# Bias accumulation moved to the end of each PSUM group, next-pass input loads moved to the scalar queue, vector setup reordered

A Trainium2 kernel in raw Bass, reviewed for correctness before it was run.

## The reference

~~~python
import numpy as np
import jax
import jax.numpy as jnp
def _softmax(x, axis=-1):
    return jax.nn.softmax(x, axis=axis)
def _gelu(x):
    return jax.nn.gelu(x, approximate=True)
def _silu(x):
    return jax.nn.silu(x)
def _sigmoid(x):
    return jax.nn.sigmoid(x)
def _layernorm(x, axis=-1, eps=1e-05):
    m = jnp.mean(x, axis=axis, keepdims=True)
    v = jnp.var(x, axis=axis, keepdims=True)
    return (x - m) / jnp.sqrt(v + eps)
def _scatter_add(tgt, idx, src, axis=0):
    return tgt.at[idx].add(src)
def _segment_sum(src, seg, n):
    return jax.ops.segment_sum(src, seg, n)
kernel_name = 'mk_cond_resid_d1_seqx_r4_9cdeb0'
def setup_inputs(seed: int=0):
    np.random.seed(seed)
    _w = jnp.asarray
    def _rec_inputs():
        import jax
        import jax.numpy as jnp
        _rk = jax.random.key(seed)
        x = -0.0003929 + 0.9999 * jax.random.normal(jax.random.fold_in(_rk, 1), (64, 64, 256), jnp.float32)
        _lenS = 64 - jax.random.randint(jax.random.fold_in(_rk, 7), (64,), 0, max(1, 64 // 4) + 1, jnp.int32)
        _lenS2 = 64 - jax.random.randint(jax.random.fold_in(_rk, 8), (64,), 0, max(1, 64 // 4) + 1, jnp.int32)
        itok_B_0_63 = jax.random.randint(jax.random.fold_in(_rk, 11), (64,), 0, 64, jnp.int32)
        return (x, itok_B_0_63)
    x, itok_B_0_63 = _rec_inputs()
    def _L0_cond_setup():
        import jax, jax.numpy as jnp
        import numpy as np
        NUM_CATEGORIES = 64
        INPUT_DIM = 256
        HIDDEN_DIM = 256
        B = 64
        S = 64
        key = jax.random.key(seed)
        kx, kc, kw = jax.random.split(key, 3)
        x = jax.random.normal(kx, (B, S, INPUT_DIM), dtype=jnp.float32)
        cat_ids = jax.random.randint(kc, (B,), 0, NUM_CATEGORIES, dtype=jnp.int32)
        W = 0.02 * jax.random.normal(kw, (NUM_CATEGORIES, INPUT_DIM, HIDDEN_DIM), dtype=jnp.float32)
        b = jnp.zeros((NUM_CATEGORIES, HIDDEN_DIM), dtype=jnp.float32)
        return {'x': x, 'cat_ids': cat_ids, 'W': W, 'b': b}
    _L0_cond_all = _L0_cond_setup()
    _L0_cond_in = {k: v for k, v in _L0_cond_all.items() if k in ('W', 'b')}
    del _L0_cond_all
    return {'x': x, 'itok_B_0_63': itok_B_0_63, 'L0_cond_W': _L0_cond_in['W'], 'L0_cond_b': _L0_cond_in['b']}
def reference(x, itok_B_0_63, L0_cond_W, L0_cond_b):
    import jax
    import jax.numpy as jnp
    def _L0_cond_ref(x, cat_ids, W, b):
        import jax, jax.numpy as jnp
        import numpy as np
        NUM_CATEGORIES = 64
        INPUT_DIM = 256
        HIDDEN_DIM = 256
        B = 64
        S = 64
        selected_W = W[cat_ids]
        selected_b = b[cat_ids]
        out = jnp.einsum('bsd,bdh->bsh', x, selected_W) + selected_b[:, None, :]
        return out
    x = x + _L0_cond_ref(x, itok_B_0_63, L0_cond_W, L0_cond_b)
    return x
_drawn_inputs = setup_inputs
def setup_inputs(seed=0):
    import zlib
    import numpy as np
    out = dict(_drawn_inputs(seed))
    spreads = {'L0_cond_b': (0.0, 0.1)}
    factors = {}
    for name, (base, spread) in spreads.items():
        noise = np.random.default_rng([zlib.crc32(name.encode()), seed]).standard_normal(out[name].shape)
        drawn = base * np.exp(spread * noise) if base else spread * noise
        out[name] = jnp.asarray(drawn.astype(out[name].dtype))
    for name, factor in factors.items():
        out[name] = (out[name] * factor).astype(out[name].dtype)
    return out
~~~

## The kernel before

This version passed the check below.

~~~python
import concourse.bass as bass
from concourse import mybir
from contextlib import ExitStack
def conditional_residual(nc, x, cat_ids, w, bias, out):
    f32, bf16, i32 = mybir.dt.float32, mybir.dt.bfloat16, mybir.dt.int32
    ALU = mybir.AluOpType
    ACT = mybir.ActivationFunctionType
    P = 128
    B, S, D = x.shape
    C, _, H = w.shape
    E = D // P
    PAIR = P // S
    TILES = 2
    G = PAIR * TILES
    GROUPS = B // G
    RING = 4
    PASSES = GROUPS // RING
    SLOTS = 2
    PARTS = 3
    BAND = 32
    BANDS = B // BAND
    x_dram = x.rearrange("(g t b) s d -> g (b s) t d", t=TILES, b=PAIR)
    out_dram = out.rearrange("(g t b) s d -> g (b s) t d", t=TILES, b=PAIR)
    w_dram = w.rearrange("c (p e) h -> c p (e h)", e=E)
    with ExitStack() as ctx:
        def sb(name, shape, dt):
            return ctx.enter_context(nc.sbuf_tensor(name, shape, dt))
        def ps(name, shape, dt):
            return ctx.enter_context(nc.psum_tensor(name, shape, dt))
        def sem(name):
            return ctx.enter_context(nc.semaphore(name))
        w_sb = sb("w_sb", [P, C * E * H], f32)
        w_ring = sb("w_ring", [P, SLOTS, G, E, H], f32)
        x_sb = sb("x_sb", [P, RING, TILES, D], f32)
        xt_sb = sb("xt_sb", [P, RING, TILES, E, P], f32)
        out_sb = sb("out_sb", [P, RING, TILES, H], f32)
        ids_all = sb("ids_all", [C, B], i32)
        ids_col = sb("ids_col", [B, 1], i32)
        first_row = sb("first_row", [1, B], i32)
        after = sb("after", [B, B], f32)
        earlier = sb("earlier", [B, B], f32)
        repeats = sb("repeats", [B, B], bf16)
        ones_col = sb("ones_col", [B, 1], bf16)
        category = sb("category", [C, 1], f32)
        off_diagonal = sb("off_diagonal", [P, P], f32)
        ident = sb("ident", [P, P], f32)
        table = sb("table", [C, H], f32)
        has_category = sb("has_category", [C, BANDS, PARTS, BAND], f32)
        rest = sb("rest", [PARTS * BAND, BANDS, H], f32)
        low = sb("low", [PARTS * BAND, BANDS, H], f32)
        mid = sb("mid", [PARTS * BAND, BANDS, H], bf16)
        bias_parts = sb("bias_parts", [PARTS * BAND, BANDS, H], bf16)
        off_band = sb("off_band", [PARTS * BAND, BAND], f32)
        own_rows = sb("own_rows", [PARTS * BAND, BAND, S], bf16)
        xt_ps = [ps(f"xt_ps{n}", [P, TILES, E, P], f32) for n in range(SLOTS)]
        out_ps = [ps(f"out_ps{n}", [P, TILES, H], f32) for n in range(RING)]
        count_ps = ps("count_ps", [1, 512], f32)
        gather_ps = ps("gather_ps", [PARTS * BAND, BANDS, H], f32)
        ids_loaded = sem("ids_loaded")
        ids_col_loaded = sem("ids_col_loaded")
        table_loaded = sem("table_loaded")
        after_made = sem("after_made")
        off_diagonal_made = sem("off_diagonal_made")
        off_band_made = sem("off_band_made")
        category_made = sem("category_made")
        earlier_made = sem("earlier_made")
        ident_made = sem("ident_made")
        own_rows_made = sem("own_rows_made")
        repeats_made = sem("repeats_made")
        counted = sem("counted")
        first_made = sem("first_made")
        has_category_made = sem("has_category_made")
        bias_gathered = sem("bias_gathered")
        split_step = sem("split_step")
        bias_split = sem("bias_split")
        x_loaded = [sem(f"x_loaded{k}") for k in range(RING)]
        w_loaded = [sem(f"w_loaded{n}") for n in range(RING * G)]
        w_copied = [sem("w_copied_by_act"), sem("w_copied_by_dve")]
        transposed = sem("transposed")
        xt_ready = sem("xt_ready")
        multiplied = sem("multiplied")
        added = sem("added")
        stored = [sem(f"stored{k}") for k in range(RING)]
        block = ctx.enter_context(nc.Block())
        def passes(eng, ahead, finish):
            def one(i, first, last):
                for k in range(RING):
                    if k < RING - 1:
                        ahead(i, k + 1, first)
                    elif not last:
                        ahead(i + 1, 0, False)
                    finish(i, k, first)
            ahead(0, 0, True)
            one(0, True, False)
            with eng.Fori(1, PASSES - 1) as i:
                one(i, False, False)
            one(PASSES - 1, False, True)
        def values(eng, row, start, n, top):
            return nc.values_load_multi_w_load_instructions(
                row[0:1, bass.ds(start, n)], engines=[eng.engine], min_val=0, max_val=top,
                skip_runtime_bounds_check_because="category numbers are below C by the reference's contract")[1]
        def slot(cat):
            return w_sb[:, bass.ds(cat * (E * H), E * H)]
        def copy_weights(eng, copy, mine, i, k, first):
            cats = values(eng, ids_all, (i * RING + k) * G, G, C - 1)
            if not (first and k < SLOTS):
                eng.wait_ge(multiplied, i * RING + k - SLOTS + 1)
            for n in range(G):
                eng.wait_ge(w_loaded[k * G + n], 16 * (i + 1))
                if n % 2 == mine:
                    copy(w_ring[:, k % SLOTS, n].rearrange("p e h -> p (e h)"), slot(cats[n])).then_inc(w_copied[mine], 1)
        @block.sync
        def _(sp):
            sp.dma_start(ids_all[:, :], cat_ids.rearrange("(o b) -> o b", o=1).to_broadcast([C, B])).then_inc(ids_loaded, 16)
            sp.dma_start(ids_col[:, :], cat_ids.rearrange("(b o) -> b o", o=1)).then_inc(ids_col_loaded, 16)
            for k in range(1, RING):
                sp.dma_start(x_sb[:, k], x_dram[k]).then_inc(x_loaded[k], 16)
            def load_weights(k, n, cat, **cond):
                sp.dma_start(slot(cat), w_dram[bass.ds(cat, 1)].rearrange("c p f -> (c p) f"), **cond).then_inc(w_loaded[k * G + n], 16)
            sp.wait_ge(ids_loaded, 16)
            load_weights(0, 0, values(sp, ids_all, 0, 1, C - 1)[0])
            sp.wait_ge(first_made, 1)
            for k in range(RING):
                cats = values(sp, ids_all, k * G, G, C - 1)
                firsts = values(sp, first_row, k * G, G, 1)
                for n in range(G):
                    if (k, n) != (0, 0):
                        load_weights(k, n, cats[n], cond=firsts[n])
            def load_next_pass(i, k):
                cats = values(sp, ids_all, ((i + 1) * RING + k) * G, G, C - 1)
                firsts = values(sp, first_row, ((i + 1) * RING + k) * G, G, 1)
                for n in range(G):
                    sp.wait_ge(w_loaded[k * G + n], 16 * (i + 1))
                    load_weights(k, n, cats[n], cond=firsts[n])
                sp.wait_ge(added, i * RING + k + 1)
                sp.dma_start(x_sb[:, k], x_dram[bass.ds((i + 1) * RING + k, 1)].rearrange("g p t d -> (g p) t d")).then_inc(x_loaded[k], 16)
            with sp.Fori(0, PASSES - 1) as i:
                for k in range(RING):
                    load_next_pass(i, k)
        @block.scalar
        def _(act):
            act.dma_start(x_sb[:, 0], x_dram[0]).then_inc(x_loaded[0], 16)
            act.dma_start(table[:, :], bias).then_inc(table_loaded, 16)
            def copy(dst, src):
                return nc.scalar.activation(dst, src, ACT.Copy)
            def ahead(i, k, first):
                act.wait_ge(transposed, i * RING + k + 1)
                if not first:
                    act.wait_ge(multiplied, (i - 1) * RING + k + 1)
                copy(xt_sb[:, k], xt_ps[k % SLOTS][:]).then_inc(xt_ready, 1)
                if first and k == 0:
                    act.wait_ge(ids_loaded, 16)
                copy_weights(act, copy, 0, i, k, first)
            def finish(i, k, first):
                act.wait_ge(added, i * RING + k + 1)
                act.dma_start(out_dram[bass.ds(i * RING + k, 1)].rearrange("g p t d -> (g p) t d"), out_sb[:, k]).then_inc(stored[k], 16)
            passes(act, ahead, finish)
            for k in range(RING):
                act.wait_ge(stored[k], 16 * PASSES)
        @block.gpsimd
        def _(pool):
            def count(out, columns, step, multiplier):
                return nc.gpsimd.iota(out, pattern=[[step, columns]], base=0, channel_multiplier=multiplier,
                                      allow_small_or_imprecise_dtypes=True)
            count(off_diagonal[:], P, -1, 1).then_inc(off_diagonal_made, 1)
            count(after[:], B, 1, -1).then_inc(after_made, 1)
            count(category[:], 1, 0, 1).then_inc(category_made, 1)
            for part in range(PARTS):
                if part == 0:
                    pool.wait_ge(category_made, 1)
                else:
                    pool.wait_ge(off_band_made, part)
                count(off_band[part * BAND:(part + 1) * BAND, :], BAND, -1, 1).then_inc(off_band_made, 1)
        @block.vector
        def _(dve):
            nc.vector.memset(ones_col[:], 1.0)
            dve.wait_ge(off_diagonal_made, 1)
            nc.vector.tensor_scalar(ident[:], off_diagonal[:], 0.0, None, ALU.is_equal).then_inc(ident_made, 1)
            dve.wait_ge(after_made, 1)
            nc.vector.tensor_scalar(earlier[:], after[:], 0.0, None, ALU.is_gt).then_inc(earlier_made, 1)
            dve.wait_ge(earlier_made, 1)
            dve.wait_ge(ids_loaded, 16)
            dve.wait_ge(ids_col_loaded, 16)
            nc.vector.scalar_tensor_tensor(out=repeats[:], in0=ids_all[0:B, :], scalar=ids_col[:, 0:1], in1=earlier[:],
                                           op0=ALU.is_equal, op1=ALU.mult).then_inc(repeats_made, 1)
            dve.wait_ge(category_made, 1)
            for part in range(PARTS):
                last = nc.vector.tensor_scalar(has_category[:, :, part, :], ids_all[0:C, :].rearrange("c (n b) -> c n b", b=BAND),
                                               category[:, 0:1], None, ALU.is_equal)
            last.then_inc(has_category_made, 1)
            dve.wait_ge(counted, 1)
            nc.vector.tensor_scalar(first_row[:], count_ps[0:1, 0:B], 0.0, None, ALU.is_equal).then_inc(first_made, 1)
            dve.wait_ge(off_band_made, PARTS)
            nc.vector.tensor_scalar(own_rows[:], off_band[:].unsqueeze(2).to_broadcast([PARTS * BAND, BAND, S]),
                                    0.0, None, ALU.is_equal).then_inc(own_rows_made, 1)
            dve.wait_ge(bias_gathered, 1)
            nc.vector.tensor_copy(bias_parts[:], gather_ps[:]).then_inc(split_step, 1)
            dve.wait_ge(split_step, 1)
            nc.vector.tensor_tensor(rest[:], gather_ps[:], bias_parts[:], ALU.subtract).then_inc(split_step, 1)
            dve.wait_ge(split_step, 2)
            nc.vector.tensor_copy(mid[:], rest[:]).then_inc(split_step, 1)
            dve.wait_ge(split_step, 3)
            nc.vector.tensor_tensor(low[:], rest[:], mid[:], ALU.subtract).then_inc(split_step, 1)
            nc.vector.tensor_copy(bias_parts[BAND:2 * BAND], mid[BAND:2 * BAND])
            dve.wait_ge(split_step, 4)
            nc.vector.tensor_copy(bias_parts[2 * BAND:3 * BAND], low[2 * BAND:3 * BAND]).then_inc(bias_split, 1)
            def ahead(i, k, first):
                copy_weights(dve, nc.vector.tensor_copy, 1, i, k, first)
            def finish(i, k, first):
                dve.wait_ge(multiplied, i * RING + k + 1)
                if not first:
                    dve.wait_ge(stored[k], 16 * i)
                nc.vector.tensor_tensor(out_sb[:, k], out_ps[k][:], x_sb[:, k], ALU.add).then_inc(added, 1)
            passes(dve, ahead, finish)
        @block.tensor
        def _(pe):
            def ahead(i, k, first):
                g = i * RING + k
                pe.wait_ge(x_loaded[k], 16 * (i + 1))
                if not (first and k < SLOTS):
                    pe.wait_ge(xt_ready, g - SLOTS + 1)
                for t in range(TILES):
                    for e in range(E):
                        last = nc.tensor.transpose(xt_ps[k % SLOTS][:, t, e, :], x_sb[:, k, t, e::E], ident[:])
                last.then_inc(transposed, 1)
                if first and k == 0:
                    pe.wait_ge(own_rows_made, 1)
                    pe.wait_ge(bias_split, 1)
                if not first:
                    pe.wait_ge(added, (i - 1) * RING + k + 1)
                for t in range(TILES):
                    tile = g * TILES + t
                    band, at = tile // (BAND // PAIR), tile % (BAND // PAIR)
                    nc.tensor.matmul(out_ps[k][:, t, :], own_rows[:, bass.ds(at * PAIR, PAIR), :], bias_parts[:, band, :],
                                     start=(t == 0), stop=False, skip_group_check=True)
            def finish(i, k, first):
                g = i * RING + k
                pe.wait_ge(xt_ready, g + 1)
                for t in range(TILES):
                    for half in range(2):
                        pe.wait_ge(w_copied[half], g * TILES + t + 1)
                    for e in range(E):
                        for b in range(PAIR):
                            last = nc.tensor.matmul(out_ps[k][b * S:(b + 1) * S, t, :], xt_sb[:, k, t, e, b * S:(b + 1) * S],
                                                    w_ring[:, k % SLOTS, t * PAIR + b, e, :],
                                                    start=False, stop=(e == E - 1), skip_group_check=True)
                last.then_inc(multiplied, 1)
            pe.wait_ge(repeats_made, 1)
            nc.tensor.matmul(count_ps[0:1, 0:B], ones_col[:], repeats[:], start=True, stop=True).then_inc(counted, 1)
            pe.wait_ge(has_category_made, 1)
            pe.wait_ge(table_loaded, 16)
            for n in range(BANDS):
                last = nc.tensor.matmul(gather_ps[:, n, :], has_category[:, n].rearrange("c p b -> c (p b)"), table[:],
                                        start=(n == 0), stop=True, skip_group_check=True)
            last.then_inc(bias_gathered, 1)
            pe.wait_ge(ident_made, 1)
            passes(pe, ahead, finish)
_INS = ["x", "itok_B_0_63", "L0_cond_W", "L0_cond_b"]
def kernel(**inputs):
    import numpy as np
    import concourse.bacc as bacc
    from concourse import mybir as mb
    from concourse.bass_utils import run_bass_kernel_spmd
    nc = bacc.Bacc("TRN2", target_bir_lowering=False, num_devices=1)
    arrays, args = {}, []
    for name in _INS:
        a = np.ascontiguousarray(inputs[name])
        arrays[f"in_{name}"] = a
        args.append(nc.dram_tensor(f"in_{name}", a.shape, mb.dt.from_np(a.dtype), kind="ExternalInput").ap())
    shape, dtype = inputs["x"].shape, np.dtype("float32")
    out = nc.dram_tensor("out", shape, mb.dt.from_np(dtype), kind="ExternalOutput").ap()
    conditional_residual(nc, *args, out)
    return run_bass_kernel_spmd(nc, [arrays], core_ids=[0]).results[0]["out"]
~~~

## The change

The change lets the tensor engine start the weight products of a group without waiting for the bias split, so the bias is added by the last matmuls of the accumulation group instead of the first. The vector engine copies the first group's weights before it splits the bias, and builds `own_rows` earlier, while other setup is still pending. Reloads of `x_sb` are issued by the scalar engine right after the matching output store, so the sync engine can stream weights without waiting for finished groups.

~~~diff
--- before.py
+++ after.py
@@ -81,17 +81,19 @@
         multiplied = sem("multiplied")
         added = sem("added")
         stored = [sem(f"stored{k}") for k in range(RING)]
         block = ctx.enter_context(nc.Block())
-        def passes(eng, ahead, finish):
+        def passes(eng, ahead, finish, between=None):
             def one(i, first, last):
                 for k in range(RING):
                     if k < RING - 1:
                         ahead(i, k + 1, first)
                     elif not last:
                         ahead(i + 1, 0, False)
-                    finish(i, k, first)
+                    finish(i, k, first, last)
             ahead(0, 0, True)
+            if between:
+                between()
             one(0, True, False)
             with eng.Fori(1, PASSES - 1) as i:
                 one(i, False, False)
             one(PASSES - 1, False, True)
@@ -131,10 +133,8 @@
                 firsts = values(sp, first_row, ((i + 1) * RING + k) * G, G, 1)
                 for n in range(G):
                     sp.wait_ge(w_loaded[k * G + n], 16 * (i + 1))
                     load_weights(k, n, cats[n], cond=firsts[n])
-                sp.wait_ge(added, i * RING + k + 1)
-                sp.dma_start(x_sb[:, k], x_dram[bass.ds((i + 1) * RING + k, 1)].rearrange("g p t d -> (g p) t d")).then_inc(x_loaded[k], 16)
             with sp.Fori(0, PASSES - 1) as i:
                 for k in range(RING):
                     load_next_pass(i, k)
         @block.scalar
@@ -150,11 +150,13 @@
                 copy(xt_sb[:, k], xt_ps[k % SLOTS][:]).then_inc(xt_ready, 1)
                 if first and k == 0:
                     act.wait_ge(ids_loaded, 16)
                 copy_weights(act, copy, 0, i, k, first)
-            def finish(i, k, first):
+            def finish(i, k, first, last):
                 act.wait_ge(added, i * RING + k + 1)
                 act.dma_start(out_dram[bass.ds(i * RING + k, 1)].rearrange("g p t d -> (g p) t d"), out_sb[:, k]).then_inc(stored[k], 16)
+                if not last:
+                    act.dma_start(x_sb[:, k], x_dram[bass.ds((i + 1) * RING + k, 1)].rearrange("g p t d -> (g p) t d")).then_inc(x_loaded[k], 16)
             passes(act, ahead, finish)
             for k in range(RING):
                 act.wait_ge(stored[k], 16 * PASSES)
         @block.gpsimd
@@ -177,8 +179,11 @@
             dve.wait_ge(off_diagonal_made, 1)
             nc.vector.tensor_scalar(ident[:], off_diagonal[:], 0.0, None, ALU.is_equal).then_inc(ident_made, 1)
             dve.wait_ge(after_made, 1)
             nc.vector.tensor_scalar(earlier[:], after[:], 0.0, None, ALU.is_gt).then_inc(earlier_made, 1)
+            dve.wait_ge(off_band_made, PARTS)
+            nc.vector.tensor_scalar(own_rows[:], off_band[:].unsqueeze(2).to_broadcast([PARTS * BAND, BAND, S]),
+                                    0.0, None, ALU.is_equal).then_inc(own_rows_made, 1)
             dve.wait_ge(earlier_made, 1)
             dve.wait_ge(ids_loaded, 16)
             dve.wait_ge(ids_col_loaded, 16)
             nc.vector.scalar_tensor_tensor(out=repeats[:], in0=ids_all[0:B, :], scalar=ids_col[:, 0:1], in1=earlier[:],
@@ -189,30 +194,28 @@
                                                category[:, 0:1], None, ALU.is_equal)
             last.then_inc(has_category_made, 1)
             dve.wait_ge(counted, 1)
             nc.vector.tensor_scalar(first_row[:], count_ps[0:1, 0:B], 0.0, None, ALU.is_equal).then_inc(first_made, 1)
-            dve.wait_ge(off_band_made, PARTS)
-            nc.vector.tensor_scalar(own_rows[:], off_band[:].unsqueeze(2).to_broadcast([PARTS * BAND, BAND, S]),
-                                    0.0, None, ALU.is_equal).then_inc(own_rows_made, 1)
-            dve.wait_ge(bias_gathered, 1)
-            nc.vector.tensor_copy(bias_parts[:], gather_ps[:]).then_inc(split_step, 1)
-            dve.wait_ge(split_step, 1)
-            nc.vector.tensor_tensor(rest[:], gather_ps[:], bias_parts[:], ALU.subtract).then_inc(split_step, 1)
-            dve.wait_ge(split_step, 2)
-            nc.vector.tensor_copy(mid[:], rest[:]).then_inc(split_step, 1)
-            dve.wait_ge(split_step, 3)
-            nc.vector.tensor_tensor(low[:], rest[:], mid[:], ALU.subtract).then_inc(split_step, 1)
-            nc.vector.tensor_copy(bias_parts[BAND:2 * BAND], mid[BAND:2 * BAND])
-            dve.wait_ge(split_step, 4)
-            nc.vector.tensor_copy(bias_parts[2 * BAND:3 * BAND], low[2 * BAND:3 * BAND]).then_inc(bias_split, 1)
+            def split_bias():
+                dve.wait_ge(bias_gathered, 1)
+                nc.vector.tensor_copy(bias_parts[:], gather_ps[:]).then_inc(split_step, 1)
+                dve.wait_ge(split_step, 1)
+                nc.vector.tensor_tensor(rest[:], gather_ps[:], bias_parts[:], ALU.subtract).then_inc(split_step, 1)
+                dve.wait_ge(split_step, 2)
+                nc.vector.tensor_copy(mid[:], rest[:]).then_inc(split_step, 1)
+                dve.wait_ge(split_step, 3)
+                nc.vector.tensor_tensor(low[:], rest[:], mid[:], ALU.subtract).then_inc(split_step, 1)
+                nc.vector.tensor_copy(bias_parts[BAND:2 * BAND], mid[BAND:2 * BAND])
+                dve.wait_ge(split_step, 4)
+                nc.vector.tensor_copy(bias_parts[2 * BAND:3 * BAND], low[2 * BAND:3 * BAND]).then_inc(bias_split, 1)
             def ahead(i, k, first):
                 copy_weights(dve, nc.vector.tensor_copy, 1, i, k, first)
-            def finish(i, k, first):
+            def finish(i, k, first, last):
                 dve.wait_ge(multiplied, i * RING + k + 1)
                 if not first:
                     dve.wait_ge(stored[k], 16 * i)
                 nc.vector.tensor_tensor(out_sb[:, k], out_ps[k][:], x_sb[:, k], ALU.add).then_inc(added, 1)
-            passes(dve, ahead, finish)
+            passes(dve, ahead, finish, between=split_bias)
         @block.tensor
         def _(pe):
             def ahead(i, k, first):
                 g = i * RING + k
@@ -222,30 +225,30 @@
                 for t in range(TILES):
                     for e in range(E):
                         last = nc.tensor.transpose(xt_ps[k % SLOTS][:, t, e, :], x_sb[:, k, t, e::E], ident[:])
                 last.then_inc(transposed, 1)
-                if first and k == 0:
-                    pe.wait_ge(own_rows_made, 1)
-                    pe.wait_ge(bias_split, 1)
+            def finish(i, k, first, last):
+                g = i * RING + k
                 if not first:
                     pe.wait_ge(added, (i - 1) * RING + k + 1)
-                for t in range(TILES):
-                    tile = g * TILES + t
-                    band, at = tile // (BAND // PAIR), tile % (BAND // PAIR)
-                    nc.tensor.matmul(out_ps[k][:, t, :], own_rows[:, bass.ds(at * PAIR, PAIR), :], bias_parts[:, band, :],
-                                     start=(t == 0), stop=False, skip_group_check=True)
-            def finish(i, k, first):
-                g = i * RING + k
                 pe.wait_ge(xt_ready, g + 1)
                 for t in range(TILES):
                     for half in range(2):
                         pe.wait_ge(w_copied[half], g * TILES + t + 1)
                     for e in range(E):
                         for b in range(PAIR):
-                            last = nc.tensor.matmul(out_ps[k][b * S:(b + 1) * S, t, :], xt_sb[:, k, t, e, b * S:(b + 1) * S],
-                                                    w_ring[:, k % SLOTS, t * PAIR + b, e, :],
-                                                    start=False, stop=(e == E - 1), skip_group_check=True)
-                last.then_inc(multiplied, 1)
+                            nc.tensor.matmul(out_ps[k][b * S:(b + 1) * S, t, :], xt_sb[:, k, t, e, b * S:(b + 1) * S],
+                                             w_ring[:, k % SLOTS, t * PAIR + b, e, :],
+                                             start=(t == 0 and e == 0), stop=False, skip_group_check=True)
+                if first and k == 0:
+                    pe.wait_ge(own_rows_made, 1)
+                    pe.wait_ge(bias_split, 1)
+                for t in range(TILES):
+                    tile = g * TILES + t
+                    band, at = tile // (BAND // PAIR), tile % (BAND // PAIR)
+                    done = nc.tensor.matmul(out_ps[k][:, t, :], own_rows[:, bass.ds(at * PAIR, PAIR), :], bias_parts[:, band, :],
+                                            start=False, stop=True, skip_group_check=True)
+                done.then_inc(multiplied, 1)
             pe.wait_ge(repeats_made, 1)
             nc.tensor.matmul(count_ps[0:1, 0:B], ones_col[:], repeats[:], start=True, stop=True).then_inc(counted, 1)
             pe.wait_ge(has_category_made, 1)
             pe.wait_ge(table_loaded, 16)
~~~

## The check

The check is the build for the chip, then a run in the instruction-level simulator with its race detector on. The run must end, and the outputs must be finite and agree with the reference within bounds. The ways it can end:

A. it passes
B. a data race: two accesses to the same memory (SBUF, PSUM or DRAM) that nothing orders, a PSUM bank conflict among them
C. a semaphore race: a wait that different increments can meet, or an increment or clear that is not ordered with a wait and can change what the wait sees
D. deadlock or hang: instructions wait on each other for ever, whether the build finds the cycle, the simulator stops, or the run times out
E. NaN or inf turns up in an output or on the way
F. wrong values: finite, but they differ from the reference by more than the check allows
G. a read of memory that was never written or still holds another tile's data, or an access out of bounds
H. the build refuses the kernel: no space, an operand or instruction that the hardware rules do not allow, or a check of the builder such as low-precision accumulation
I. the chip stops the program with an error

## The review, before the run

The numbers are RING=4, PASSES=4, SLOTS=2, G=4, TILES=2, E=2 and PAIR=2.

**PSUM accumulation (least trusted place).** `out_ps[k]` is 2×256 fp32, exactly one 2 KiB bank.
- The opening matmul used to be one 128-partition bias matmul. Now two matmuls open the bank, because `start=(t == 0 and e == 0)` holds for b=0 (partitions 0–63) and b=1 (64–127).
- The Trainium skill's PSUM page says a starting matmul clears written-bits over its whole bank, but only in the 32-partition quadrants it writes. So b=0 clears quadrants 0 and 1, b=1 clears 2 and 3, and neither erases the other's sums.
- The t=1 columns are cleared by the same two starts. Their e=0 matmul overwrites and e=1 accumulates.
- The bias matmuls use `start=False` after every column on all 128 partitions is written, so they add everywhere. A model that cleared all partitions would lose b=0's e=0 product; that is the remaining risk.
- Across passes, `pe.wait_ge(added, (i - 1) * RING + k + 1)` now stands in `finish`, ahead of the first write to `out_ps[k]`. The vector read of the previous pass is therefore ordered.

**x_sb reload.** The scalar engine issues it after `act.wait_ge(added, i * RING + k + 1)`.
- `added` follows the vector read of `x_sb[:, k]`. That read follows `multiplied`, which follows the transposes in PE program order. Both readers are covered.
- `if not last` issues loads for i=0,1,2, so each `x_loaded[k]` ends at 64, matching PE's last wait `16 * (i + 1)`.
- For k≥1 the first increment comes from sync and later ones from scalar. PE's wait for the earlier load precedes `added`, so increments never overlap.

**Deadlock on the scalar queue.** Scalar runs `ahead(1,0)` before `finish(0,3)`.
- `ahead(1,0)` needs `transposed` ≥ 5, so PE needs `x_loaded[0]` ≥ 32. `finish(0,0)` issued that load earlier.
- PE also needs `xt_ready` ≥ 3, given by scalar's `ahead(0,2)`. The weight copy needs `multiplied` ≥ 3, and PE's `finish(0,2)` precedes its `ahead(1,0)`.
- Later trips repeat this pattern.

**First group.**
- Vector `ahead(0,0)` needs `w_loaded`, which needs `first_made`, issued before `passes`.
- `split_bias` needs `bias_gathered`, which PE signals before its own `passes`.
- PE's first `finish` waits for `bias_split`, which vector signals before its `finish(0,0)`. There is no cycle.

**Sync without the `added` wait.**
- `w_sb` has one slot per category and conditional loads fill each slot once, so no slot is reused.
- Each `w_loaded[j]` has one DMA in flight, because `sp.wait_ge(w_loaded[k * G + n], 16 * (i + 1))` precedes the next.
- Scalar and vector may see a larger value than they wait for, but the waits are ≥. The old version already allowed this at k=0.
- A repeated category is safe. Both engines wait in order on all four loads of every group, including the first occurrence.

**w_ring and xt_sb reuse.** `multiplied` now rides on the last bias matmul. PE matmuls finish in order, so it covers the weight products. `w_copied` rises by 2 per group per engine, matching `g * TILES + t + 1`.

**Vector setup.** `own_rows` waits for `off_band_made` = 3, which only gpsimd raises and which needs nothing from vector. The `split_step` chain is unchanged.

**Indices.** In the loop `tile` is at most (2·4+3)·2+1 = 23, so `band` ≤ 1 and `at * PAIR` ≤ 30, in bounds. All three `finish` functions take `last`, and `passes` supplies it.

**Space and registers.** The eight banks and the SBUF tensors are unchanged. Scalar gains one dynamic DRAM address, of the form sync used.

**Numerics.** Only the fp32 summation order differs. The three bf16 bias parts still multiply ones.

Chances: A 89%, B 2%, C 2%, D 1%, E 1%, F 3%, G 0.5%, H 1%, I 0.5%.

Forecast: A

## The result

The version passed the check.

## Why

The pass fits a change in which each moved step keeps the ordering it had, or gets an equivalent one. No run with a part left out is shown, so the slips below are worked from the code and were not run.

**Opening the PSUM bank.** `out_ps[k]` holds 2×256 fp32, which is one whole bank.
- With `start=(t == 0 and e == 0)`, two matmuls open it. b=0 writes partitions 0–63 and b=1 writes 64–127.
- The Trainium skill's PSUM page says a starting matmul clears written-bits, not data, across the bank, but only in the 32-partition quadrants it writes. b=1 therefore leaves b=0's sums alone, and the two starts together clear both t halves everywhere.
- The bias matmuls use `start=False` on columns already written, so they add.
- With `start=(e == 0)`, the t=1 starts would clear the bits of t=0's columns. The t=0 bias matmul would then overwrite the products, giving finite but wrong rows.
- With a start on b=0 alone, partitions 64–127 would keep their old bits, so the products there could add to what the bank already held.

**Closing the group.** `done.then_inc(multiplied, 1)` sits on the last bias matmul. PE matmuls finish in order, so `multiplied` covers the products and the bias. Left on the last weight matmul, it would let the vector engine read the bank while bias matmuls were still writing.

**Reusing the bank.** `pe.wait_ge(added, (i - 1) * RING + k + 1)` moved to `finish`, together with the first write to `out_ps[k]`. Placed after the weight matmuls, it would leave the order with the previous pass's vector read to other waits, the reload's among them: PE's `ahead(i, k)` waits for an `x_loaded[k]` whose load scalar issues after that same `added` value.

**Reloading x_sb.** The scalar engine issues the load after `act.wait_ge(added, i * RING + k + 1)`.
- `added` is raised by the instruction that reads `x_sb[:, k]`. That instruction waits for `multiplied`, which follows the transposes in PE order. Both readers are done.
- `if not last` gives loads for i=0, 1 and 2. With the initial load, each `x_loaded[k]` ends at 64, which is PE's last wait.
- Without that test, i=3 would address `x_dram` groups 16–19 of 16.

**Progress on the scalar queue.** `ahead(1,0)` waits for `transposed` ≥ 5, so PE needs `x_loaded[0]` ≥ 32. `finish(0,0)` stands earlier in scalar's order and issues that load.

**Place of the bias split.** `between()` runs after the vector engine's `ahead(0,0)` and before its `finish(0,0)`. Had `split_bias` stood after `one(0, True, False)`, the vector engine's `finish(0,0)` would come before it in code order and wait for `multiplied`. PE's `finish(0,0)` waits for `bias_split` before its `multiplied` increment, so neither would move.

**Sync without the `added` wait.** Sync can run further ahead on weights. Each category owns a slot in `w_sb`, and `cond=firsts[n]` fills it once, so nothing still in use is overwritten. `sp.wait_ge(w_loaded[k * G + n], 16 * (i + 1))` keeps one load in flight per semaphore.

**Not settled.** The pass does not isolate any of these places. The error bound is not printed, and no time was measured, so whether the change is faster stays open.

## On a chip

The quadrant-wise clearing that the two starting matmuls need is reported as measured on trn2 silicon by the Trainium skill's PSUM page, so that part has support beyond the simulator. Nothing shown runs this kernel on a chip. Real DMA timing, the conditional weight loads and any gain in speed therefore remain open.

## The review in hindsight

The forecast of A was right. The deciding step was the accumulation argument: "b=0 clears quadrants 0 and 1, b=1 clears 2 and 3, and neither erases the other's sums." It rested on a stated rule and was carried through to the t=1 columns and the closing bias matmuls. It also named what a different clearing model would cost, namely b=0's e=0 product.

The deadlock check was done with real counts (`transposed` ≥ 5, `x_loaded[0]` ≥ 32, `xt_ready` ≥ 3, `multiplied` ≥ 3). Each was traced to an earlier step in its producer's order.

One new overlap got only a passing line. PE can now write group products into `out_ps[0]` while the vector engine is still reading `gather_ps` in `split_bias`; before, PE waited for `bias_split` ahead of those writes. The review says only that "The eight banks and the SBUF tensors are unchanged." The overlap is safe because `gather_ps` is 2×256 fp32 and fills a bank of its own.

## What to carry to other kernels

When an accumulation group is reordered, list which matmuls carry the start flag and work out the bank and quadrants each one clears. Then check that every later accumulating matmul finds its columns either cleared by this group's starts or written by this group since, with no bits left set from anything older.
Move the completion increment to the new last matmul, and keep the bank-reuse wait in front of the new first one.
When a load moves to another engine's queue, recount its semaphore over all passes, and check that the queue's earlier waits do not depend on that load.
